# A change to a kernel

A Trainium2 kernel in raw Bass. Each change is traced through the code before it is run; then its result is given, and at the end why.

## The inputs

The reference program's inputs, by name, type and shape:

~~~text
x: float32 [2, 256, 512]
ctx_4096: float32 [2, 512, 512]
mask_1x1xSxS2_ff0: float32 [1, 1, 256, 512]
L0_xattn_x1_scale: float32 [1]
L0_xattn_x1_zp: float32 [1]
L0_xattn_x2_scale: float32 [1]
L0_xattn_x2_zp: float32 [1]
L0_ffn_w1: int32 [5504, 64]
L0_ffn_s1: float32 [11008]
L0_ffn_w2: int32 [5504, 64]
L0_ffn_s2: float32 [11008]
L0_ffn_w3: int32 [5504, 64]
L0_ffn_s3: float32 [11008]
L1_xattn_q_proj_w: float32 [4096, 512]
L1_xattn_k_proj_w: float32 [1024, 512]
L1_xattn_v_proj_w: float32 [1024, 512]
L1_xattn_o_proj_w: float32 [512, 4096]
L1_xattn_q_norm_w: float32 [128]
L1_xattn_k_norm_w: float32 [128]
L1_ffn_gate_w: float32 [8, 512]
L1_ffn_gate_b: float32 [8]
L1_ffn_expert_w: float32 [8, 512, 512]
L1_ffn_expert_b: float32 [8, 512]
~~~

## The kernel

This version passes the check below. Parts that the changes do not touch are left out, as marked.

~~~python
from contextlib import ExitStack
import concourse.bass as bass
from concourse import mybir
ALU = mybir.AluOpType
ACT = mybir.ActivationFunctionType
AX = mybir.AxisListType
F32 = mybir.dt.float32
F16 = mybir.dt.float16
BF16 = mybir.dt.bfloat16
I32 = mybir.dt.int32
P = 128
B, S, S2, D = 2, 256, 512, 512
T = B * S // P
C = D // P
KT = S2 // P
HEADS, KV, HD = 32, 8, 128
REP = HEADS // KV
G = KV * B
QT = S // P
GROUP = 64
HIDDEN = 1376
HT = -(-HIDDEN // P)
# ... lines 23 to 28 stand in the diff
O_SCALE = 16.0
ROUND = 12582912.0
MID = 128.0
BIG = 3.0e38
WV, WQ, WO, WE = 4, 6, 14, 22
ITEMS = 30
ITEM = 2048
FFN_INT, FFN_SC = 1024, 1536
def kernel_program(nc, x_in, stream, nat_in, ffn_int, ffn_scale, mask_in, small_in, shift_in, ident_in, bias_in, out):
    with ExitStack() as ctx:
# ... lines 39 to 45 left out
        x_res = at(0, T * D, F32).rearrange("p (t d) -> p t d", t=T)
        xn = at(8, T * D, F32).rearrange("p (t d) -> p t d", t=T)
        xT_hi = at(16, C * 512, F16).rearrange("p (c n) -> p c n", c=C)
        xT_lo = at(20, C * 512, F16).rearrange("p (c n) -> p c n", c=C)
        kT_hi = at(24, KV * B * S2, F16).rearrange("p (h n) -> p h n", h=KV)
        kT_lo = at(40, KV * B * S2, F16).rearrange("p (h n) -> p h n", h=KV)
        kT_flat = [at(24, KV * B * S2, F16), at(40, KV * B * S2, F16)]
# ... lines 53 to 60 left out
        wo_hi = [at(104 + 8 * s, ITEM, F16) for s in range(2)]
        wo_lo = [at(108 + 8 * s, ITEM, F16) for s in range(2)]
# ... lines 63 to 70 left out
        q2 = at(172, B * KT * D, BF16).rearrange("p (b k n) -> p b k n", b=B, k=KT)
        q1T = at(180, KT * 512, BF16).rearrange("p (k n) -> p k n", k=KT)
        k_unit = at(184, 2 * 512, F32).rearrange("p (s n) -> p s n", s=2)
# ... lines 74 to 76 left out
        cross = at(200, 2 * D, F32).rearrange("p (s n) -> p s n", s=2)
# ... lines 78 to 88 left out
        wq_hi = [at(188 + 8 * s, ITEM, F16) for s in range(2)]
        wq_lo = [at(192 + 8 * s, ITEM, F16) for s in range(2)]
        pT_hi = [at(188 + 8 * s, KT * 512, F16).rearrange("p (k n) -> p k n", k=KT) for s in range(2)]
        pT_lo = [at(192 + 8 * s, KT * 512, F16).rearrange("p (k n) -> p k n", k=KT) for s in range(2)]
        bias_f = at(24, D, F32)[0:EXPERTS, :]
        oneT = at(26, T * P, F16)[0:EXPERTS, :].rearrange("e (t n) -> e t n", t=T)
# ... lines 95 to 120 left out
        first = sb("first", [P, T], F32)
        onehot = sb("onehot", [P, T, EXPERTS], F32)
        onehot_s = sb("onehot_s", [P, T, EXPERTS], F32)
        bank = [ctx.enter_context(nc.psum_tensor(f"bank{i}", [P, 512], F32)) for i in range(8)]
# ... lines 125 to 127 left out
        nat_loaded = [sem(f"nat_loaded{b}") for b in range(B)]
        mask_loaded = sem("mask_loaded")
        bias_loaded = sem("bias_loaded")
# ... lines 131 to 134 left out
        dve_step = sem("dve_step")
        pool_step = sem("pool_step")
        cut_hi = sem("cut_hi")
        cut_lo = sem("cut_lo")
# ... lines 139 to 144 left out
        xT_cut_lo = sem("xT_cut_lo")
# ... lines 146 to 153 left out
        cross_used = sem("cross_used")
# ... lines 155 to 159 left out
        n_turned = sem("n_turned")
        n_hi = sem("n_hi")
        n_lo = sem("n_lo")
# ... lines 163 to 181 left out
        ffn_out = sem("ffn_out")
# ... lines 183 to 193 left out
        o_group = sem("o_group")
        o_out = sem("o_out")
        logits = sem("logits")
# ... lines 197 to 199 left out
        bias_out = sem("bias_out")
        bias_added = sem("bias_added")
        e_unit = sem("e_unit")
        e_added = sem("e_added")
        def wait(eng, s, count):
            if not (isinstance(count, int) and count <= 0):
                eng.wait_ge(s, count)
        def chunks(a):
            return a.rearrange("p (c n) -> p c n", c=C)
# ... lines 209 to 215 left out
        def _(sp):
            def load_item(r, slot):
                sp.wait_ge(cut_lo, 2 * C if isinstance(r, int) and r < 4 else C * (r - 1))
                sp.dma_start(ring[:, slot, :], stream[r]).then_inc(ring_in[slot], 16)
            def load_ffn(j, par):
                wait(sp, w2_scaled, j - 1)
# ... lines 222 to 230 left out
            sp.dma_start(x_res, x_in.rearrange("(t p) d -> p t d", p=P)).then_inc(x_loaded, 16)
# ... lines 232 to 249 left out
            sp.dma_start(bias_f, bias_in).then_inc(bias_loaded, 16)
# ... lines 251 to 253 left out
            for t in range(T):
                sp.wait_ge(e_added, T * (EXPERTS - 1) + t + 1)
                sp.dma_start(out[t * P:(t + 1) * P, :], x_res[:, t, :]).then_inc(out_stored, 16)
            sp.wait_ge(out_stored, 16 * T)
        @block.gpsimd
        def _(pool):
            steps = [0]
            def then(ins):
                steps[0] += 1
                ins.then_inc(pool_step, 1)
                pool.wait_ge(pool_step, steps[0])
            pool.wait_ge(cst_ready, 1)
            pool.wait_ge(ln_rstd, 1)
            for t in range(T):
                then(nc.gpsimd.tensor_scalar(xn[:, t, :], x_res[:, t, :], ln_mv[:, t, 0:1], ln_r[:, t:t + 1],
                                             ALU.subtract, ALU.mult))
                nc.gpsimd.tensor_scalar(xn[:, t, :], xn[:, t, :], cst[:, 0:1], small[:, 1:2],
                                        ALU.mult, ALU.add).then_inc(x_scaled, 1)
# ... lines 272 to 287 left out
            with pool.Fori(1, HT // 2) as m:
# ... lines 289 to 295 left out
            def normalise(k, u):
                pool.wait_ge(inverted, k + 1)
                nc.gpsimd.tensor_tensor(xn[:, u % 4, :], xn[:, u % 4, :],
                                        inv_p[:, u % 4:u % 4 + 1].broadcast_to([P, S2]),
                                        ALU.mult).then_inc(p_ready, 1)
            with pool.Fori(0, G) as g:
# ... lines 302 to 304 left out
        def _(act):
            def cut(r, par, target, scale, pieces=range(C)):
                for p in pieces:
                    if p == 0:
                        act.wait_ge(ring_in[par], 8 * (r - par))
                    nc.scalar.activation(target[:, p, :], chunks(ring[:, par, :])[:, p, :], ACT.Copy,
                                         scale=scale).then_inc(cut_hi, 1)
# ... lines 312 to 319 stand in the diff
                                         ACT.Copy).then_inc(xT_cut_hi, 1)
            def norm_square(n, par, square, source):
                act.wait_ge(n_proj, n + 1)
                wait(act, n_inv, n - 1)
                for h in range(REP):
                    nc.scalar.activation(square[:, par, h * HD:(h + 1) * HD], source[:, h * HD:(h + 1) * HD],
                                         ACT.Square, scale=1.0 / W_SCALE,
                                         accum_out=sumsq[:, par, h:h + 1]).then_inc(n_square, 1)
                act.wait_ge(n_square, REP * (n + 1))
                nc.scalar.activation(rms[:, par, :], sumsq[:, par, :], ACT.Sqrt, bias=eps[:],
                                     scale=1.0 / HD).then_inc(n_rms, 1)
            def norm_hi(n, par, target, weight):
                act.wait_ge(n_turned, n + 1)
                nc.scalar.activation(target, bank[2 + par][:].rearrange("p (h n) -> p h n", h=REP), ACT.Copy,
                                     scale=weight).then_inc(n_hi, 1)
            def first_cut(p):
                act.wait_ge(start_in[p], 32)
                for r in range(2):
                    nc.scalar.activation(cut_target(r)[0][:, p, :], chunks(ring[:, r, :])[:, p, :], ACT.Copy,
                                         scale=[1.0, W_SCALE][r]).then_inc(cut_hi, 1)
            for p in range(C):
                first_cut(p)
            def k_tail(half, i, par):
                norm_hi(8 * half + i, par, kT_hi[:, REP * half:REP * half + REP, bass.ds(i * P, P)], cst[:, 11:12])
# ... lines 344 to 349 left out
            def v_cut_piece(i):
                piece = bass.ds(i * 512, 512)
                nc.scalar.activation(wv_flat[0][:, piece], ring_flat[:, piece], ACT.Copy,
                                     scale=W_SCALE).then_inc(cut_hi, 1)
# ... lines 354 to 376 left out
            nc.scalar.activation(gate_hi[:], small[:, 24:56], ACT.Copy, scale=W_SCALE).then_inc(cst_ready, 1)
            for t in range(T):
                layer_norm_std(1, t, t + 1)
            def v_step(half, i, par):
                act.wait_ge(v_proj, 8 * half + i + 1)
                nc.scalar.activation(v_hi[:, REP * half:REP * half + REP, bass.ds(i * P, P)],
                                     bank[par][:].rearrange("p (h n) -> p h n", h=REP), ACT.Copy,
                                     scale=1.0 / W_SCALE).then_inc(v_cut_hi, 1)
            def w13_floats(j, par):
                act.wait_ge(w13_nibbles, j + 1)
                wait(act, w13_cut_lo, j - 1)
                nc.scalar.activation(w13_f[par], nib[:, 0:1024], ACT.Copy).then_inc(w13_float, 1)
            def w2_floats(j, par):
                act.wait_ge(w2_nibbles, j + 1)
                wait(act, w2_cut_lo, j - 1)
                nc.scalar.activation(w2_f[par], nib[:, 1024:1536], ACT.Copy).then_inc(w2_float, 1)
            def w13_hi_part(j, par):
                act.wait_ge(w13_scaled, j + 1)
                wait(act, ab_done, j - 1)
                nc.scalar.activation(w13_hi[par], w13_f[par], ACT.Copy, scale=W_SCALE).then_inc(w13_cut_hi, 1)
            def w2_hi_part(j, par):
                act.wait_ge(w2_scaled, j + 1)
                wait(act, ffn_tile, j - 1)
                nc.scalar.activation(w2_hi[par], w2_f[par], ACT.Copy, scale=W_SCALE).then_inc(w2_cut_hi, 1)
# ... lines 401 to 421 left out
            def q_cut(kv, par, pieces=range(C)):
                if 0 in pieces and not (isinstance(kv, int) and kv < 2):
                    act.wait_ge(n_proj, 16 + 4 * kv - 4)
                cut(WQ + kv, par, chunks(wq_hi[par]), W_SCALE, pieces)
            def ffn_step(j, par):
                weights_in(j, par)
                act.wait_ge(ab_done, j + 1)
                wait(act, h_ready, j - 1)
                nc.scalar.activation(xn[:, par, :], bank[2 * par][:], ACT.Silu, scale=1.0 / W_SCALE).then_inc(silu_a, 1)
                act.wait_ge(h_ready, j + 1)
                wait(act, ffn_tile, j - 1)
                nc.scalar.activation(h_hi[par], xn[:, 2 + par, :], ACT.Copy).then_inc(h_cut_hi, 1)
# ... lines 434 to 436 left out
            with act.Fori(1, 4) as m:
# ... lines 438 to 442 left out
                    q_cut(0, 0)
            def q_target(flat, kv, t):
                base = kv * (B * REP * S) + (t // QT) * (REP * S)
                return flat[:, bass.ds(base, REP * S)].rearrange("p (h n) -> p h n", h=REP)[
# ... lines 447 to 464 stand in the diff
                q_group(2 * m, 0)
                q_group(2 * m + 1, 1)
            q_group(6, 0)
# ... lines 468 to 476 stand in the diff
                                     scale=O_SCALE / P_SCALE).then_inc(o_hi, 1)
            def attend(g, u):
                k = 8 * g + u
                first, last = isinstance(g, int) and g == 0, isinstance(g, int) and g == G
                if not (first and u < 3) and not (last and u >= 3):
                    w = (u + 5) % 8
                    act.wait_ge(p_turned, k - 2)
                    if u >= 3:
                        wait(act, pv_done, 2 * g + w // 4 - 1)
                    else:
                        wait(act, pv_done, 2 * g - 2)
                    pair, h, qt = w // 4, w // 2 % 2, w % 2
                    nc.scalar.activation(pT_hi[pair][:, :, h * S + qt * P:h * S + (qt + 1) * P],
                                         bank[4 + w % 2][:].rearrange("p (k n) -> p k n", k=KT),
                                         ACT.Copy, scale=P_SCALE).then_inc(p_hi, 1)
                if not last:
                    act.wait_ge(masked, k + 1)
                    nc.scalar.activation(xn[:, u % 4, :], xn[:, u % 4, :], ACT.Exp, bias=nmax[:, u % 4:u % 4 + 1],
                                         scale=-1.0, accum_out=psum_p[:, u % 4:u % 4 + 1]).then_inc(exped, 1)
                if u == 0 and not (isinstance(g, int) and g < 2):
                    o_hi_part(2 * g - 3, 1)
                if u == 4 and not first:
                    o_hi_part(2 * g - 2, 0)
            for u in range(8):
# ... lines 501 to 508 stand in the diff
            for u in range(8):
                attend(G, u)
                if u >= C:
                    o_cut(1, 1, [u - C])
            o_hi_part(2 * G - 1, 1)
            def e_cut(j, par):
                wait(act, e_unit, T * (j - 1))
                cut(WE + j, par, chunks(wq_hi[par]), W_SCALE)
            with act.Fori(1, KV // 2) as m:
                o_cut(2 * m, 0)
# ... lines 519 to 527 stand in the diff
        @block.vector
        def _(dve):
            steps = [0]
            def then(ins):
                steps[0] += 1
                ins.then_inc(dve_step, 1)
                dve.wait_ge(dve_step, steps[0])
            def cut(c, par, hi, lo, scale, pieces=range(C)):
                for p in pieces:
                    dve.wait_ge(cut_hi, C * c + p + 1)
                    nc.vector.scalar_tensor_tensor(lo[:, p, :], chunks(ring[:, par, :])[:, p, :], scale,
                                                   hi[:, p, :], ALU.mult, ALU.subtract).then_inc(cut_lo, 1)
            def layer_norm_stats(t):
                then(nc.vector.bn_stats(ln_st[:, t, :], x_res[:, t, :]))
                nc.vector.bn_aggr(ln_mv[:, t, :], ln_st[:, t, :]).then_inc(ln_stats, 1)
            def layer_norm_out(stage, t):
                dve.wait_ge(ln_std, 1 + T * (stage - 1) + t + 1)
# ... lines 545 to 552 stand in the diff
                                            xT_hi[:, :, t * P:(t + 1) * P], ALU.subtract).then_inc(xT_cut_lo, 1)
            def norm_scale(n, par, unit, source):
                dve.wait_ge(n_rms, n + 1)
                nc.vector.reciprocal(inv_rms[:, par, :], rms[:, par, :]).then_inc(n_inv, 1)
                dve.wait_ge(n_inv, n + 1)
                wait(dve, n_turned, n - 1)
                nc.vector.scalar_tensor_tensor(
                    unit[:, par, :].rearrange("p (h n) -> p h n", h=REP),
                    source[:].rearrange("p (h n) -> p h n", h=REP), 1.0 / W_SCALE,
                    inv_rms[:, par, :].unsqueeze(2).broadcast_to([P, REP, HD]), ALU.mult,
                    ALU.mult).then_inc(n_unit, 1)
            def norm_lo(n, par, hi, lo, weight):
                dve.wait_ge(n_hi, n + 1)
                nc.vector.scalar_tensor_tensor(lo, bank[2 + par][:].rearrange("p (h n) -> p h n", h=REP), weight,
                                               hi, ALU.mult, ALU.subtract).then_inc(n_lo, 1)
            nc.vector.memset(ones_b[:], 1.0)
            nc.vector.memset(eps[:], EPS)
            for p in range(C):
                for r in range(2):
                    hi, lo = cut_target(r)
                    dve.wait_ge(cut_hi, 2 * p + r + 1)
                    nc.vector.scalar_tensor_tensor(lo[:, p, :], chunks(ring[:, r, :])[:, p, :], [1.0, W_SCALE][r],
                                                   hi[:, p, :], ALU.mult, ALU.subtract).then_inc(cut_lo, 1)
# ... lines 576 to 585 left out
            def v_cut_piece(i):
                piece = bass.ds(i * 512, 512)
                dve.wait_ge(cut_hi, C * WV + i + 1)
                nc.vector.scalar_tensor_tensor(wv_flat[1][:, piece], ring_flat[:, piece], W_SCALE,
                                               wv_flat[0][:, piece], ALU.mult, ALU.subtract).then_inc(cut_lo, 1)
            def quantise_tokens(t):
# ... lines 592 to 595 left out
                nc.vector.tensor_reduce(row_sum[:, t:t + 1], q1[:, t, :], AX.X, ALU.add).then_inc(q1_ready, 1)
            def quantise_context(b):
                dve.wait_ge(nat_scaled, b + 1)
                nc.vector.tensor_scalar(q2[:, b, :, :], chunks(nat[:, b, :]), ROUND, ROUND + MID,
                                        ALU.add, ALU.subtract).then_inc(q2_ready, 1)
# ... lines 601 to 620 left out
            def first_rstd():
# ... lines 622 to 626 left out
                nc.vector.tensor_tensor(ln_r[:], ln_r[:], first[:], ALU.mult).then_inc(ln_rstd, 1)
# ... lines 628 to 643 left out
            with dve.Fori(1, 3) as m:
# ... lines 645 to 657 left out
            then(nc.vector.tensor_scalar(row_term[:], row_sum[:], cst[:, 4:5], cst[:, 5:6], ALU.mult, ALU.add))
            for b in range(B):
                dve.wait_ge(col_sum, b + 1)
                then(nc.vector.tensor_scalar(col_term[:, b, :], bank[4 + b][:], cst[:, 3:4], None, ALU.mult))
# ... lines 662 to 668 stand in the diff
                    dve.wait_ge(cross_used, t + 1)
                    then(nc.vector.scalar_tensor_tensor(x_res[:, t, :], cross[:, t % 2, :], cst[:, 2:3],
                                                        x_res[:, t, :], ALU.mult, ALU.add))
                    layer_norm_stats(t)
                if t:
                    layer_norm_out(1, t - 1)
            def v_step(half, i, par):
                hs = slice(REP * half, REP * half + REP)
                dve.wait_ge(v_cut_hi, 8 * half + i + 1)
                nc.vector.scalar_tensor_tensor(v_lo[:, hs, bass.ds(i * P, P)],
                                               bank[par][:].rearrange("p (h n) -> p h n", h=REP), 1.0 / W_SCALE,
                                               v_hi[:, hs, bass.ds(i * P, P)], ALU.mult,
                                               ALU.subtract).then_inc(v_cut_lo, 1)
            def unpack_w13(j, par):
                dve.wait_ge(ffn_in[par], 16 * (j + 2 - par))
                wait(dve, w13_float, j)
                words = raw_int[par][:, 0:512].rearrange("p (m h) -> p m h", m=4)
                out13 = nib[:, 0:1024].rearrange("p (m b h) -> p m b h", m=4, b=2)
                for b in range(2):
                    ins = nc.vector.tensor_scalar(out13[:, :, b, :], words, shift[:, 4 + b:5 + b], 28,
                                                  ALU.logical_shift_left, ALU.arith_shift_right)
                ins.then_inc(w13_nibbles, 1)
            def unpack_w2(j, par):
                wait(dve, w2_float, j)
                out2 = nib[:, 1024:1536].rearrange("p (q r) -> p q r", r=4)
                for r in range(4):
                    ins = nc.vector.tensor_scalar(out2[:, :, r], raw_int[par][:, 512 + 128 * r:640 + 128 * r],
                                                  shift[:, r:r + 1], 28, ALU.logical_shift_left,
                                                  ALU.arith_shift_right)
                ins.then_inc(w2_nibbles, 1)
            def w13_lo_part(j, par):
                dve.wait_ge(w13_cut_hi, j + 1)
                nc.vector.scalar_tensor_tensor(w13_lo[par], w13_f[par], W_SCALE, w13_hi[par], ALU.mult,
                                               ALU.subtract).then_inc(w13_cut_lo, 1)
            def w2_lo_part(j, par):
                dve.wait_ge(w2_cut_hi, j + 1)
                nc.vector.scalar_tensor_tensor(w2_lo[par], w2_f[par], W_SCALE, w2_hi[par], ALU.mult,
                                               ALU.subtract).then_inc(w2_cut_lo, 1)
# ... lines 707 to 727 left out
            def q_cut(kv, par, pieces=range(C)):
                cut(WQ + kv, par, chunks(wq_hi[par]), chunks(wq_lo[par]), W_SCALE, pieces)
            def ffn_step(j, par):
                weights_in(j, par)
                dve.wait_ge(silu_a, j + 1)
                wait(dve, h_cut_lo, j - 1)
                nc.vector.scalar_tensor_tensor(xn[:, 2 + par, :], xn[:, par, :], 1.0 / W_SCALE,
                                               bank[2 * par + 1][:], ALU.mult, ALU.mult).then_inc(h_ready, 1)
                dve.wait_ge(h_cut_hi, j + 1)
                nc.vector.tensor_tensor(h_lo[par], xn[:, 2 + par, :], h_hi[par], ALU.subtract).then_inc(h_cut_lo, 1)
# ... lines 738 to 740 left out
            with dve.Fori(1, 4) as m:
                ffn_step(2 * m, 0)
                ffn_step(2 * m + 1, 1)
            for j in range(8, HT):
# ... lines 745 to 776 stand in the diff
                q_group(2 * m, 0)
                q_group(2 * m + 1, 1)
# ... lines 779 to 787 stand in the diff
                                               O_SCALE / P_SCALE, q_hi[:, bass.ds(m * 512, 512)], ALU.mult,
                                               ALU.subtract).then_inc(o_lo, 1)
            def attend(g, u):
                k = 8 * g + u
                first, last = isinstance(g, int) and g == 0, isinstance(g, int) and g == G
                if not (first and u < 2) and not (last and u > 1):
                    dve.wait_ge(exped, k - 1)
                    v = (u + 2) % 4
                    nc.vector.reciprocal(inv_p[:, v:v + 1], psum_p[:, v:v + 1]).then_inc(inverted, 1)
                if not last:
                    dve.wait_ge(scored, k + 1)
# ... lines 799 to 804 stand in the diff
                    dve.wait_ge(p_hi, k - 3)
                    cols = slice(h * S + qt * P, h * S + (qt + 1) * P)
                    nc.vector.scalar_tensor_tensor(pT_lo[pair][:, :, cols],
                                                   bank[4 + w % 2][:].rearrange("p (k n) -> p k n", k=KT), P_SCALE,
                                                   pT_hi[pair][:, :, cols], ALU.mult,
                                                   ALU.subtract).then_inc(p_lo, 1)
                if not last:
                    nc.vector.tensor_tensor_reduce(xn[:, u % 4, :], bank[u % 4][:], mask[:, u % 2, :], -1.0, BIG,
                                                   ALU.add, ALU.min, nmax[:, u % 4:u % 4 + 1]).then_inc(masked, 1)
                if u == 1 and not (isinstance(g, int) and g < 2):
                    o_lo_part(2 * g - 3, 1)
                if u == 5 and not first:
# ... lines 817 to 826 stand in the diff
            for u in range(8):
                attend(G, u)
                if u >= C:
                    o_cut(1, 1, [u - C])
            o_lo_part(2 * G - 1, 1)
            def e_cut(j, par):
                cut(WE + j, par, chunks(wq_hi[par]), chunks(wq_lo[par]), W_SCALE)
            with dve.Fori(1, KV // 2) as m:
                o_cut(2 * m, 0)
                o_cut(2 * m + 1, 1)
            e_cut(0, 0)
            e_cut(1, 1)
# ... lines 839 to 849 stand in the diff
            for t in range(T):
                then(nc.vector.tensor_scalar(cand[:, t, :], lg[:, t, :], top[:, t:t + 1], float(EXPERTS),
                                             ALU.is_lt, ALU.mult))
                then(nc.vector.tensor_tensor(cand[:, t, :], cand[:, t, :], index, ALU.add))
            then(nc.vector.tensor_reduce(first[:], cand[:], AX.X, ALU.min))
            for t in range(T):
# ... lines 856 to 886 stand in the diff
                n = 0
                for (w_hi, w_lo), (m_hi, m_lo) in pairs:
                    for w, m in ((w_hi, m_hi), (w_hi, m_lo), (w_lo, m_hi)):
                        mm = nc.tensor.matmul(out_ap, w, m, start=start and n == 0,
# ... lines 891 to 898 stand in the diff
                                                 ident[:])
                    mm.then_inc(xT_turned, 1)
            def norm_turn(n, par, unit):
                pe.wait_ge(n_unit, n + 1)
                wait(pe, n_lo, n - 1)
                for h in range(REP):
                    mm = nc.tensor.transpose(bank[2 + par][:, h * HD:(h + 1) * HD],
                                             unit[:, par, h * HD:(h + 1) * HD], ident[:])
                mm.then_inc(n_turned, 1)
            def kv_project(i, par, half, w_hi, w_lo):
                tile = bass.ds(i * P, P)
                return three(bank[par][:], [((cT_hi[:, c, tile], cT_lo[:, c, tile]),
                                             (w_hi[:, half, c * 512:(c + 1) * 512],
                                              w_lo[:, half, c * 512:(c + 1) * 512])) for c in range(C)])
            def k_step(half, i, par):
                n = 8 * half + i
                wait(pe, n_unit, n - 1)
                if isinstance(n, int) and n == 0:
                    for c in range(C):
                        pe.wait_ge(cut_lo, 2 * (c + 1))
                        mm = three(bank[0][:], [((cT_hi[:, c, 0:P], cT_lo[:, c, 0:P]),
# ... lines 920 to 922 left out
                    mm.then_inc(n_proj, 1)
                else:
                    kv_project(i, par, half, wk_hi, wk_lo).then_inc(n_proj, 1)
                if not (isinstance(n, int) and n < 2):
                    norm_turn(n - 2, par, k_unit)
# ... lines 928 to 931 left out
            pe.wait_ge(cut_lo, C * 3)
            with pe.Fori(2, 4) as m:
                for u in range(2):
                    k_step(0, 2 * m + u, u)
            pe.wait_ge(cut_lo, C * 4)
            with pe.Fori(0, 4) as m:
                for u in range(2):
                    k_step(1, 2 * m + u, u)
            norm_turn(14, 0, k_unit)
            def turn_q1(t):
                pe.wait_ge(q1_ready, t + 1)
                wait(pe, q1T_ready, t - 1)
                for c in range(KT):
# ... lines 945 to 975 stand in the diff
            turn_x(1)
            with pe.Fori(0, 2) as m:
                for u in range(4):
                    v_step(1, 4 * m + u, u)
            def ffn_ab(j, par):
                pe.wait_ge(w13_cut_lo, j + 1)
                wait(pe, h_ready, j - 1)
                for mat in range(2):
                    mm = three(bank[2 * par + mat][:],
                               [((w13_hi[par][:, (4 * mat + c) * P:(4 * mat + c + 1) * P],
                                  w13_lo[par][:, (4 * mat + c) * P:(4 * mat + c + 1) * P]),
                                 (xT_hi[:, c, :], xT_lo[:, c, :])) for c in range(C)])
                mm.then_inc(ab_done, 1)
            def ffn_down(j, par, start=False, stop=False):
                pe.wait_ge(h_cut_lo, j + 1)
                pe.wait_ge(w2_cut_lo, j + 1)
                for t in range(T):
                    tok = slice(t * P, (t + 1) * P)
                    mm = three(bank[4 + t][:], [((h_hi[par][:, tok], h_lo[par][:, tok]), (w2_hi[par], w2_lo[par]))],
                               start=start, stop=stop)
                    if stop:
                        mm.then_inc(ffn_out, 1)
                if not stop:
                    mm.then_inc(ffn_tile, 1)
            pe.wait_ge(xT_cut_lo, T)
# ... lines 1001 to 1004 left out
            with pe.Fori(1, HT // 2) as m:
                ffn_ab(2 * m, 0)
                ffn_down(2 * m - 1, 1)
                ffn_ab(2 * m + 1, 1)
                ffn_down(2 * m, 0)
# ... lines 1010 to 1021 stand in the diff
                                            (wq_hi[par][:, c * 512:(c + 1) * 512],
                                             wq_lo[par][:, c * 512:(c + 1) * 512])) for c in range(C)]
                          ).then_inc(n_proj, 1)
                    if not (isinstance(n, int) and n < 18):
                        norm_turn(n - 2, t % 2, xn[:, 0:2, :])
            q_group(0, 0)
            q_group(1, 1)
            with pe.Fori(1, KV // 2) as m:
# ... lines 1030 to 1037 stand in the diff
                if not last:
                    wait(pe, masked, k - 3)
                    h, qt = u // 2, u % 2
                    off = g * (REP * S) + h * S + qt * P
                    three(bank[u % 4][:], [((q_hi[:, bass.ds(off, P)], q_lo[:, bass.ds(off, P)]),
                                            (kT_flat[0][:, bass.ds(g * S2, S2)],
                                             kT_flat[1][:, bass.ds(g * S2, S2)]))]).then_inc(scored, 1)
                if not first:
                    pair, c = u // 4, u % 4
                    if c == 0:
                        pe.wait_ge(p_lo, 8 * g - 4 if pair == 0 else 8 * g)
                        wait(pe, o_lo, 2 * g - 3 + pair)
                    off = (g - 1) * S2 + c * P
                    mm = three(bank[6 + pair][:], [((v_flat[0][:, bass.ds(off, P)], v_flat[1][:, bass.ds(off, P)]),
                                                    (pT_hi[pair][:, c, :], pT_lo[pair][:, c, :]))],
                               start=(c == 0), stop=(c == KT - 1))
                    if c == KT - 1:
                        mm.then_inc(pv_done, 1)
                if not (first and u < 3) and not (last and u >= 3):
                    w = (u + 5) % 8
                    pe.wait_ge(p_ready, k - 2)
                    wait(pe, p_lo, k - 4)
                    for c in range(KT):
# ... lines 1061 to 1067 stand in the diff
            with pe.Fori(2, G) as g:
                for u in range(8):
                    attend(g, u)
            for u in range(8):
                attend(G, u)
            def o_step(kv, par, start=False, stop=False):
                pe.wait_ge(o_lo, 4 * kv + 4)
                pe.wait_ge(cut_lo, C * (WO + kv + 1))
                for t in range(T):
                    pairs = []
                    for h in range(REP):
                        off = kv * (B * REP * S) + (t // QT) * (REP * S) + h * S + (t % QT) * P
                        pairs.append(((q_hi[:, bass.ds(off, P)], q_lo[:, bass.ds(off, P)]),
                                      (wo_hi[par][:, h * D:(h + 1) * D], wo_lo[par][:, h * D:(h + 1) * D])))
                    mm = three(bank[t][:], pairs, start=start, stop=stop)
                    if stop:
                        mm.then_inc(o_out, 1)
                if not stop:
                    mm.then_inc(o_group, 1)
            pe.wait_ge(masked, 8 * G)
            o_step(0, 0, start=True)
            o_step(1, 1)
            with pe.Fori(1, KV // 2 - 1) as m:
                o_step(2 * m, 0)
# ... lines 1092 to 1130 stand in the diff
    return np.concatenate([a, pad]).reshape((HT, P) + a.shape[1:])
def kernel(**inputs):
    import numpy as np
    import concourse.bacc as bacc
# ... lines 1135 to 1138 left out
    order = np.arange(D).reshape(2, 2, 2, GROUP).transpose(0, 2, 1, 3).reshape(-1)
# ... lines 1140 to 1145 left out
    stream += [item(wq[:, 512 * g:512 * g + 512]) for g in range(KV)]
    stream += [item(wo[512 * g:512 * g + 512]) for g in range(KV)]
    stream += [item(a["L1_ffn_expert_w"][j].T[order][:, order]) for j in range(EXPERTS)]
# ... lines 1149 to 1161 left out
    part = np.arange(P)
# ... lines 1163 to 1184 left out
~~~

## The check

Each version is built for the chip and then run in the instruction-level simulator with its race detector on. The run must end, and the outputs must be finite and agree with the reference within bounds. A version can fail by a data race, a semaphore race, a deadlock, NaN or inf, wrong values, a read of memory that it has not written, or a refusal by the build. The simulator fills memory that was never written with NaN and refuses most reads of bytes that still belong to an earlier tile.

## Change 1, to the kernel above

~~~diff
--- before.py
+++ after.py
@@ -23,6 +23,8 @@
 EXPERTS = 8
 EPS = 1e-5
 Q_BANKS = [0, 1, 4, 5]
+E_BANKS = [[4, 5, 6, 7], [2, 3, 6, 7]]
+CROSS_BANKS = [6, 7, 2, 3]
 Q_PIECES = [[0, 1], [2], [3], []]
 W_SCALE = 64.0
 P_SCALE = 1024.0
@@ -312,8 +314,8 @@
             def layer_norm_std(stage, t0, t1):
                 act.wait_ge(ln_stats, T * stage + t1)
                 nc.scalar.activation(ln_sd[:, t0:t1], ln_mv[:, t0:t1, 1], ACT.Sqrt, bias=eps[:]).then_inc(ln_std, 1)
-            def turned_x(stage):
-                for t in range(T):
+            def turned_x(stage, tiles=range(T)):
+                for t in tiles:
                     act.wait_ge(xT_turned, T * (stage - 1) + t + 1)
                     nc.scalar.activation(xT_hi[:, :, t * P:(t + 1) * P],
                                          bank[4 + t][:].rearrange("p (c n) -> p c n", c=C),
@@ -447,18 +449,25 @@
                     :, :, (t % QT) * P:(t % QT + 1) * P]
             def q_tail(kv, t):
                 norm_hi(16 + 4 * kv + t, t % 2, q_target(q_hi, kv, t), cst[:, 10:11])
+            def o_cut(kv, par, pieces=range(C)):
+                wait(act, o_group, kv - 1)
+                cut(WO + kv, par, chunks(wo_hi[par]), W_SCALE, pieces)
             def q_group(kv, par):
                 for t in range(T):
-                    if not (isinstance(kv, int) and kv + 1 >= KV):
+                    if isinstance(kv, int) and kv + 1 >= KV:
+                        o_cut(0, 0, Q_PIECES[t])
+                    else:
                         q_cut(kv + 1, 1 - par, Q_PIECES[t])
                     norm_square(16 + 4 * kv + t, t % 2, xn[:, 2:4, :], bank[Q_BANKS[t]])
                     if t >= 2:
                         q_tail(kv, t - 2)
                     elif not (isinstance(kv, int) and kv == 0):
                         q_tail(kv - 1, T + t - 2)
-            for t in range(T):
-                layer_norm_std(2, t, t + 1)
-            turned_x(2)
+            for t in range(T + 1):
+                if t < T:
+                    layer_norm_std(2, t, t + 1)
+                if t:
+                    turned_x(2, [t - 1])
             q_group(0, 0)
             q_group(1, 1)
             with act.Fori(1, 3) as m:
@@ -468,9 +477,6 @@
             q_group(7, 1)
             q_tail(7, T - 2)
             q_tail(7, T - 1)
-            def o_cut(kv, par, pieces=range(C)):
-                wait(act, o_group, kv - 1)
-                cut(WO + kv, par, chunks(wo_hi[par]), W_SCALE, pieces)
             def o_hi_part(m, pair):
                 act.wait_ge(pv_done, m + 1)
                 nc.scalar.activation(q_hi[:, bass.ds(m * 512, 512)], bank[6 + pair][:], ACT.Copy,
@@ -501,8 +507,6 @@
                 attend(0, u)
             for u in range(8):
                 attend(1, u)
-                if u % 2 == 0:
-                    o_cut(0, 0, [u // 2])
             with act.Fori(2, G) as g:
                 for u in range(8):
                     attend(g, u)
@@ -519,9 +523,11 @@
                 o_cut(2 * m + 1, 1)
             e_cut(0, 0)
             e_cut(1, 1)
-            for t in range(T):
-                layer_norm_std(3, t, t + 1)
-            turned_x(3)
+            for t in range(T + 1):
+                if t < T:
+                    layer_norm_std(3, t, t + 1)
+                if t:
+                    turned_x(3, [t - 1])
             with act.Fori(1, EXPERTS // 2) as m:
                 e_cut(2 * m, 0)
                 e_cut(2 * m + 1, 1)
@@ -545,8 +551,8 @@
                 then(nc.vector.reciprocal(ln_r[:, t:t + 1], ln_sd[:, t:t + 1]))
                 nc.vector.tensor_scalar(xn[:, t, :], x_res[:, t, :], ln_mv[:, t, 0:1], ln_r[:, t:t + 1],
                                         ALU.subtract, ALU.mult).then_inc(xn_ready, 1)
-            def turned_x(stage):
-                for t in range(T):
+            def turned_x(stage, tiles=range(T)):
+                for t in tiles:
                     dve.wait_ge(xT_cut_hi, T * (stage - 1) + t + 1)
                     nc.vector.tensor_tensor(xT_lo[:, :, t * P:(t + 1) * P],
                                             bank[4 + t][:].rearrange("p (c n) -> p c n", c=C),
@@ -662,7 +668,7 @@
             for t in range(T + 1):
                 if t < T:
                     dve.wait_ge(cross_done, t + 1)
-                    ins = nc.vector.scalar_tensor_tensor(cross[:, t % 2, :], bank[6 + t % 2][:],
+                    ins = nc.vector.scalar_tensor_tensor(cross[:, t % 2, :], bank[CROSS_BANKS[t]][:],
                                                          row_term[:, t:t + 1], col_term[:, t // QT, :],
                                                          ALU.add, ALU.add)
                     ins.then_inc(cross_used, 1)
@@ -745,32 +751,37 @@
                 ffn_step(j, j % 2)
                 if j == 8:
                     q_cut(0, 0)
-            def residual(stage, done, per, banks, scale):
-                for t in range(T + 1):
+            def residual(stage, done, banks, scale):
+                for t in range(T + 2):
                     if t < T:
-                        dve.wait_ge(done, per + t)
+                        dve.wait_ge(done, t + 1)
                         then(nc.vector.scalar_tensor_tensor(x_res[:, t, :], banks[t][:], scale, x_res[:, t, :],
                                                             ALU.mult, ALU.add))
                         layer_norm_stats(t)
-                    if t:
+                    if 0 < t <= T:
                         layer_norm_out(stage, t - 1)
-            residual(2, ffn_out, 1, bank[4:8], 1.0 / W_SCALE)
+                    if t >= 2:
+                        turned_x(stage, [t - 2])
+            residual(2, ffn_out, bank[4:8], 1.0 / W_SCALE)
             def q_target(flat, kv, t):
                 base = kv * (B * REP * S) + (t // QT) * (REP * S)
                 return flat[:, bass.ds(base, REP * S)].rearrange("p (h n) -> p h n", h=REP)[
                     :, :, (t % QT) * P:(t % QT + 1) * P]
             def q_tail(kv, t):
                 norm_lo(16 + 4 * kv + t, t % 2, q_target(q_hi, kv, t), q_target(q_lo, kv, t), cst[:, 10:11])
+            def o_cut(kv, par, pieces=range(C)):
+                cut(WO + kv, par, chunks(wo_hi[par]), chunks(wo_lo[par]), W_SCALE, pieces)
             def q_group(kv, par):
                 for t in range(T):
-                    if not (isinstance(kv, int) and kv + 1 >= KV):
+                    if isinstance(kv, int) and kv + 1 >= KV:
+                        o_cut(0, 0, Q_PIECES[t])
+                    else:
                         q_cut(kv + 1, 1 - par, Q_PIECES[t])
                     norm_scale(16 + 4 * kv + t, t % 2, xn[:, 0:2, :], bank[Q_BANKS[t]])
                     if t >= 2:
                         q_tail(kv, t - 2)
                     elif not (isinstance(kv, int) and kv == 0):
                         q_tail(kv - 1, T + t - 2)
-            turned_x(2)
             q_group(0, 0)
             q_group(1, 1)
             with dve.Fori(1, 3) as m:
@@ -779,9 +790,6 @@
             q_group(6, 0)
             q_group(7, 1)
             q_tail(7, T - 2)
-            q_tail(7, T - 1)
-            def o_cut(kv, par, pieces=range(C)):
-                cut(WO + kv, par, chunks(wo_hi[par]), chunks(wo_lo[par]), W_SCALE, pieces)
             def o_lo_part(m, pair):
                 dve.wait_ge(o_hi, m + 1)
                 nc.vector.scalar_tensor_tensor(q_lo[:, bass.ds(m * 512, 512)], bank[6 + pair][:],
@@ -799,6 +807,8 @@
                     wait(dve, p_turned, k - 3)
                     if first and u == 0:
                         dve.wait_ge(mask_loaded, 16)
+                    if first and u < 2:
+                        dve.wait_ge(n_turned, 16 + T * KV - 1 + u)
                 if not (first and u < 4) and not (last and u >= 4):
                     w = (u + 4) % 8
                     pair, h, qt = w // 4, w // 2 % 2, w % 2
@@ -817,10 +827,10 @@
                     o_lo_part(2 * g - 2, 0)
             for u in range(8):
                 attend(0, u)
+                if u == 0:
+                    q_tail(7, T - 1)
             for u in range(8):
                 attend(1, u)
-                if u % 2 == 0:
-                    o_cut(0, 0, [u // 2])
             with dve.Fori(2, G) as g:
                 for u in range(8):
                     attend(g, u)
@@ -839,11 +849,14 @@
             dve.wait_ge(cst_ready, 2)
             then(nc.vector.scalar_tensor_tensor(gate_lo[:], small[:, 24:56], W_SCALE, gate_hi[:], ALU.mult,
                                                 ALU.subtract))
-            residual(3, o_out, 1, bank[0:4], 1.0 / (W_SCALE * O_SCALE))
-            turned_x(3)
+            residual(3, o_out, bank[0:4], 1.0 / (W_SCALE * O_SCALE))
+            bias_hl = [wo_hi[0][0:EXPERTS, 0:D], wo_lo[0][0:EXPERTS, 0:D]]
+            dve.wait_ge(bias_loaded, 16)
+            then(nc.vector.tensor_scalar(bias_hl[0], bias_f[:], W_SCALE, None, ALU.mult))
+            then(nc.vector.scalar_tensor_tensor(bias_hl[1], bias_f[:], W_SCALE, bias_hl[0], ALU.mult, ALU.subtract))
             gate_bias, index = small[:, 8:16], small[:, 16:24]
             for t in range(T):
-                dve.wait_ge(logits, T)
+                dve.wait_ge(logits, t + 1)
                 then(nc.vector.scalar_tensor_tensor(lg[:, t, :], bank[0][:, t * EXPERTS:(t + 1) * EXPERTS],
                                                     1.0 / W_SCALE, gate_bias, ALU.mult, ALU.add))
             then(nc.vector.tensor_reduce(top[:], lg[:], AX.X, ALU.max))
@@ -856,31 +869,31 @@
                 then(nc.vector.tensor_scalar(onehot[:, t, :], index, first[:, t:t + 1], None, ALU.is_equal))
                 nc.vector.tensor_scalar(onehot_s[:, t, :], onehot[:, t, :], 1.0 / W_SCALE, None,
                                         ALU.mult).then_inc(chosen, 1)
-            bias_hl = [wo_hi[0][0:EXPERTS, 0:D], wo_lo[0][0:EXPERTS, 0:D]]
-            dve.wait_ge(bias_loaded, 16)
-            then(nc.vector.tensor_scalar(bias_hl[0], bias_f[:], W_SCALE, None, ALU.mult))
-            then(nc.vector.scalar_tensor_tensor(bias_hl[1], bias_f[:], W_SCALE, bias_hl[0], ALU.mult, ALU.subtract))
             dve.wait_ge(choice_turned, 1)
             nc.vector.tensor_copy(oneT, bank[1][0:EXPERTS, :].rearrange("e (t n) -> e t n", t=T)).then_inc(
                 choice_T, 1)
-            for t in range(T):
-                dve.wait_ge(bias_out, t + 1)
-                nc.vector.scalar_tensor_tensor(x_res[:, t, :], bank[2 + t % 2][:], 1.0 / W_SCALE,
-                                               x_res[:, t, :], ALU.mult, ALU.add).then_inc(bias_added, 1)
-            dve.wait_ge(bias_added, T)
-            def expert(j, following=None):
+            def expert(j, par, following=None):
                 for t in range(T):
                     if t == 1 and following is not None:
                         e_cut(*following)
                     dve.wait_ge(e_unit, T * j + t + 1)
                     wait(dve, e_added, T * (j - 1) + t + 1)
-                    nc.vector.scalar_tensor_tensor(x_res[:, t, :], bank[4 + t][:], onehot_s[:, t, bass.ds(j, 1)],
-                                                   x_res[:, t, :], ALU.mult, ALU.add).then_inc(e_added, 1)
-            expert(0)
-            with dve.Fori(1, EXPERTS // 2) as m:
-                expert(2 * m - 1, (2 * m, 0))
-                expert(2 * m, (2 * m + 1, 1))
-            expert(EXPERTS - 1)
+                    nc.vector.scalar_tensor_tensor(x_res[:, t, :], bank[E_BANKS[par][t]][:],
+                                                   onehot_s[:, t, bass.ds(j, 1)], x_res[:, t, :], ALU.mult,
+                                                   ALU.add).then_inc(e_added, 1)
+            expert(0, 0)
+            expert(1, 1, (2, 0))
+            dve.wait_ge(e_added, 2 * T)
+            for t in range(T):
+                dve.wait_ge(bias_out, t + 1)
+                nc.vector.scalar_tensor_tensor(x_res[:, t, :], bank[t][:], 1.0 / W_SCALE,
+                                               x_res[:, t, :], ALU.mult, ALU.add).then_inc(bias_added, 1)
+            dve.wait_ge(bias_added, T)
+            with dve.Fori(1, EXPERTS // 2 - 1) as m:
+                expert(2 * m, 0, (2 * m + 1, 1))
+                expert(2 * m + 1, 1, (2 * m + 2, 0))
+            expert(EXPERTS - 2, 0, (EXPERTS - 1, 1))
+            expert(EXPERTS - 1, 1)
         @block.tensor
         def _(pe):
             def three(out_ap, pairs, start=True, stop=True):
@@ -891,8 +904,8 @@
                                               stop=stop and n == 3 * len(pairs) - 1, skip_group_check=True)
                         n += 1
                 return mm
-            def turn_x(stage):
-                for t in range(T):
+            def turn_x(stage, tiles=range(T)):
+                for t in tiles:
                     pe.wait_ge(xn_ready, T * (stage - 1) + t + 1)
                     for c in range(C):
                         mm = nc.tensor.transpose(bank[4 + t][:, c * P:(c + 1) * P], xn[:, t, c * P:(c + 1) * P],
@@ -945,31 +958,34 @@
                     mm = nc.tensor.transpose(bank[6 + t % 2][:].bitcast(BF16)[:, c * P:(c + 1) * P],
                                              q1[:, t, c * P:(c + 1) * P], ident_b[:])
                 mm.then_inc(q1_turned, 1)
-            turn_q1(0)
-            turn_q1(1)
-            norm_turn(15, 1, k_unit)
-            for b in range(B):
+            def sum_columns(b):
                 pe.wait_ge(q2_ready, b + 1)
                 for c in range(KT):
                     mm = nc.tensor.matmul(bank[4 + b][:], ones_b[:], q2[:, b, c, :], start=(c == 0),
                                           stop=(c == KT - 1))
                 mm.then_inc(col_sum, 1)
+            turn_q1(0)
+            turn_q1(1)
+            sum_columns(0)
+            norm_turn(15, 1, k_unit)
+            sum_columns(1)
             turn_q1(2)
             turn_q1(3)
             pe.wait_ge(q1T_ready, T)
+            pe.wait_ge(n_lo, 16)
             for t in range(T):
-                wait(pe, cross_used, t - 1)
                 for c in range(KT):
-                    mm = nc.tensor.matmul(bank[6 + t % 2][:], q1T[:, c, t * P:(t + 1) * P], q2[:, t // QT, c, :],
+                    mm = nc.tensor.matmul(bank[CROSS_BANKS[t]][:], q1T[:, c, t * P:(t + 1) * P], q2[:, t // QT, c, :],
                                           start=(c == 0), stop=(c == KT - 1))
                 mm.then_inc(cross_done, 1)
             def v_step(half, i, par):
                 n = 8 * half + i
                 wait(pe, v_cut_lo, n - 3)
                 kv_project(i, par, half, wv_hi, wv_lo).then_inc(v_proj, 1)
-            pe.wait_ge(n_lo, 16)
             pe.wait_ge(cut_lo, C * (WV + 2))
             for u in range(4):
+                if u == 2:
+                    pe.wait_ge(cross_used, T)
                 v_step(0, u, u)
             for u in range(4):
                 v_step(0, 4 + u, u)
@@ -1010,12 +1026,15 @@
             ffn_ab(HT - 1, 0)
             ffn_down(HT - 2, 1)
             ffn_down(HT - 1, 0, stop=True)
-            turn_x(2)
-            pe.wait_ge(xT_cut_lo, 2 * T)
+            def turn_ahead(stage, t):
+                turn_x(stage, [0, 1] if t == 0 else [t + 1] if t + 1 < T else [])
+                pe.wait_ge(xT_cut_lo, T * (stage - 1) + t + 1)
             def q_group(kv, par):
                 pe.wait_ge(cut_lo, C * (WQ + kv + 1))
                 for t in range(T):
                     n = 16 + 4 * kv + t
+                    if isinstance(kv, int) and kv == 0:
+                        turn_ahead(2, t)
                     wait(pe, n_unit, n - 3)
                     tok = slice(t * P, (t + 1) * P)
                     three(bank[Q_BANKS[t]][:], [((xT_hi[:, c, tok], xT_lo[:, c, tok]),
@@ -1030,8 +1049,6 @@
                 q_group(2 * m, 0)
                 q_group(2 * m + 1, 1)
             norm_turn(16 + 4 * KV - 2, 0, xn[:, 0:2, :])
-            norm_turn(16 + 4 * KV - 1, 1, xn[:, 0:2, :])
-            pe.wait_ge(n_lo, 16 + 4 * KV)
             def attend(g, u):
                 k = 8 * g + u
                 first, last = isinstance(g, int) and g == 0, isinstance(g, int) and g == G
@@ -1061,7 +1078,12 @@
                         mm = nc.tensor.transpose(bank[4 + w % 2][:, c * P:(c + 1) * P],
                                                  xn[:, w % 4, c * P:(c + 1) * P], ident[:])
                     mm.then_inc(p_turned, 1)
+            pe.wait_ge(n_lo, 16 + 4 * KV - 2)
             for u in range(8):
+                if u == 2:
+                    norm_turn(16 + 4 * KV - 1, 1, xn[:, 0:2, :])
+                if u in (2, 3):
+                    pe.wait_ge(n_lo, 16 + 4 * KV - 3 + u)
                 attend(0, u)
             for u in range(8):
                 attend(1, u)
@@ -1092,39 +1114,47 @@
                 o_step(2 * m + 1, 1)
             o_step(KV - 2, 0)
             o_step(KV - 1, 1, stop=True)
-            turn_x(3)
-            for t in range(T):
-                pe.wait_ge(xT_cut_lo, 3 * T + t + 1 - T)
+            def gate(t):
                 tok = slice(t * P, (t + 1) * P)
                 three(bank[0][:, t * EXPERTS:(t + 1) * EXPERTS],
                       [((xT_hi[:, c, tok], xT_lo[:, c, tok]),
                         (gate_hi[:, c * EXPERTS:(c + 1) * EXPERTS], gate_lo[:, c * EXPERTS:(c + 1) * EXPERTS]))
                        for c in range(C)]).then_inc(logits, 1)
-            def expert(j, par):
-                pe.wait_ge(cut_lo, C * (WE + j + 1))
-                for t in range(T):
-                    wait(pe, e_added, T * (j - 1) + t + 1)
-                    tok = slice(t * P, (t + 1) * P)
-                    three(bank[4 + t][:], [((xT_hi[:, c, tok], xT_lo[:, c, tok]),
-                                            (wq_hi[par][:, c * 512:(c + 1) * 512],
-                                             wq_lo[par][:, c * 512:(c + 1) * 512])) for c in range(C)]
-                          ).then_inc(e_unit, 1)
-            expert(0, 0)
+            def expert_tile(j, par, t):
+                if t == 0:
+                    pe.wait_ge(cut_lo, C * (WE + j + 1))
+                wait(pe, e_added, T * (j - (1 if t >= 2 else 2)) + t + 1)
+                tok = slice(t * P, (t + 1) * P)
+                three(bank[E_BANKS[par][t]][:], [((xT_hi[:, c, tok], xT_lo[:, c, tok]),
+                                                  (wq_hi[par][:, c * 512:(c + 1) * 512],
+                                                   wq_lo[par][:, c * 512:(c + 1) * 512])) for c in range(C)]
+                      ).then_inc(e_unit, 1)
+            for t in range(T):
+                turn_ahead(3, t)
+                gate(t)
+                expert_tile(0, 0, t)
+            expert_tile(1, 1, 0)
+            expert_tile(1, 1, 1)
             pe.wait_ge(chosen, T)
             for t in range(T):
                 mm = nc.tensor.transpose(bank[1][0:EXPERTS, t * P:(t + 1) * P], onehot[:, t, :], ident[:])
             mm.then_inc(choice_turned, 1)
+            expert_tile(1, 1, 2)
+            expert_tile(1, 1, 3)
             pe.wait_ge(choice_T, 1)
             for t in range(T):
-                wait(pe, bias_added, t - 1)
+                if t == 2:
+                    pe.wait_ge(e_added, T + 2)
                 for hl in range(2):
                     part = (wo_hi if hl == 0 else wo_lo)[0][0:EXPERTS, 0:D]
-                    mm = nc.tensor.matmul(bank[2 + t % 2][:], oneT[:, t, :], part, start=(hl == 0), stop=(hl == 1))
+                    mm = nc.tensor.matmul(bank[t][:], oneT[:, t, :], part, start=(hl == 0), stop=(hl == 1))
                 mm.then_inc(bias_out, 1)
-            expert(1, 1)
             with pe.Fori(1, EXPERTS // 2) as m:
-                expert(2 * m, 0)
-                expert(2 * m + 1, 1)
+                for t in range(T):
+                    expert_tile(2 * m, 0, t)
+                pe.wait_ge(bias_added, T)
+                for t in range(T):
+                    expert_tile(2 * m + 1, 1, t)
 def hidden_tiles(a):
     import numpy as np
     pad = np.zeros((HT * P - a.shape[0],) + a.shape[1:], a.dtype)
~~~

### Trace

**1. Inventory.**
- Constants: `E_BANKS`, `CROSS_BANKS`.
- ACT: `turned_x` takes tiles. `o_cut` of item 14 moves from `attend(1, u)` into `q_group` for kv=7. The stage 2 and 3 std and `turned_x` calls interleave.
- DVE: cross reads `CROSS_BANKS`. `residual` interleaves `turned_x`. `q_tail(7, 3)` moves behind `attend(0, 0)`, with `n_turned` waits added. The bias halves are made earlier. The logits wait goes from `T` to `t + 1`. The bias add moves behind expert 1, and the expert banks alternate.
- PE: `sum_columns` is split around `norm_turn(15)`. The `n_lo` 16 wait moves up, and `cross_used` is now waited on at v-step 2. `turn_ahead` is added, `norm_turn(47)` moves into the attention, and gate, experts, choice and bias are interleaved.

**2. Cross banks.** Tiles 0..3 go to banks 6, 7, 2, 3. Banks 6 and 7 last held `turn_q1(2)` and `turn_q1(3)`; `pe.wait_ge(q1T_ready, T)` covers them. Banks 2 and 3 held norms 14 and 15; `pe.wait_ge(n_lo, 16)` now stands before the loop. V-steps 0 and 1 use banks 0 and 1, whose k sources were read before `n_lo` 16. Steps 2 and 3 overwrite banks 2 and 3 after `cross_used` 4. Could `sum_columns(0)` ahead of `norm_turn(15)` block? That depends on where DVE quantises the context, which is in left-out lines, so nothing is concluded.

**3. Stage 2 pipeline.** T=4.
- DVE trips: t=0 residual 0; t=1 residual 1, out 0; t=2 residual 2, out 1, turned 0; t=3 residual 3, out 2, turned 1; t=4 out 3, turned 2; t=5 turned 3.
- ACT trips: std 0; std 1, turned 0; std 2, turned 1; std 3, turned 2; turned 3.
- PE: turn 0 and 1, wait `xT_cut_lo` 5, project; turn 2, wait 6; turn 3, wait 7; wait 8.

Is there a cycle? DVE out 1 needs `ln_std` from ACT trip 1, which comes before ACT waits for turned tile 0. Of these DVE trips, tile 0 needs only `xn_ready` from out 0. DVE turned 3 needs PE turn 3, which waits only for cut 6. No cycle appears.

Bank 4 is reused by projection t=2 after cut 7, and bank 5 by t=3 after cut 8. `norm_turn(16)` stands after turn 3, and DVE writes `xn[:, 0:2]` only after all four turned tiles. These accesses are ordered.

**4. Item 14.** `Q_PIECES` gives [0,1], [2], [3], []: four pieces, each once. ACT waits `ring_in[0]` at 8·14=112. Item 13 was cut in group 6, so item 14's load condition, `cut_lo` 52, is reachable. Counts run 57 to 60, and `o_step(0)` waits for 60. No printed user of the `wo_hi[0]` bytes lies between; other names there are left out.

**5. Norm 47 inside attention.** PE waits `n_lo` 46, then scores u=0 and u=1 into banks 0 and 1. At u=2 it turns norm 47 into bank 3 from `xn[:, 1, :]`, waits `n_lo` 47, and scores into bank 2. At u=3 it waits `n_lo` 48 before bank 3. DVE's write of `xn[:, 0, :]` waits `n_turned` 47, and of `xn[:, 1, :]` waits 48.

Does it hang? DVE does norm_lo(46), attend(0,0), then norm_lo(47), needing `n_hi` 48. ACT runs norm_hi(47) before its attention, and that needs `n_turned` 48. PE reaches that turn needing `n_unit` 48 and `n_lo` 46, both available. The chain ends.

**6. Stage 3 turns.** The pipeline is that of step 3, with `xT_cut_lo` 9..12. `gate(0)` writes bank 0 after `xn_ready` 9, hence after residual 0 has read it. `expert_tile(0,0,t)` writes bank 4+t after that tile's cut. `gate_lo` is complete before `residual(3)`.

**7. Logits.** Every gate writes one bank: `three(bank[0][:, t * EXPERTS:(t + 1) * EXPERTS], ...)`. The read of tile t is from the same `bank[0]`, now after `dve.wait_ge(logits, t + 1)`.

Is DVE late enough anyway? Its order is turned_x(3,[3]), giving `xT_cut_lo` 12; the bias wait; two `then` operations on bias halves; then logits. PE for t=3 waits `xT_cut_lo` 12 and only then runs `gate(3)`. So gate 3 starts after the last turned tile, and DVE's read of tile 0 starts after that same point, with `logits` 1 long met.

Nothing makes DVE's reads of tiles 0, 1 and 2 follow gate 3: they need 1, 2 and 3, and the fourth increment comes only when gate 3 ends. The reverse order has no line either: gate 3 waits on no semaphore raised by those reads. `bias_loaded` comes from a DMA; a hidden SP wait on `logits` could be imagined, but no printed line shows one.

**8. Does disjointness of columns help?** Gate 3 writes columns 24..31, while DVE reads 0..7, 8..15 and 16..23. All are in bank 0 on all 128 partitions, so all four quadrants are shared. The Trainium skill's PSUM page states that TensorE writing and VectorE reading one bank × quadrant together collide even at disjoint columns, and that guarding must go by bank. The old `dve.wait_ge(logits, T)` ordered every read behind all four gates, and that wait is gone.

**9. How close are they in time?** After turning tile 3, PE has gate 2 and `expert_tile(0,0,2)`, twelve 512-column matmuls, about 2.6 µs warm. DVE meanwhile waits for ACT's cut, makes its own, and runs two 512-column bias operations, also a few microseconds. The windows are near each other, and an ordering-based detector needs no overlap.

**10. Remaining places.**
- `bias_hl` in `wo_hi[0]`, `wo_lo[0]`: `o_out` 4 follows the last reader, `o_step(6, 0)`.
- Bias tiles in banks 0..3: bank 0 follows `chosen`, bank 1 follows `choice_T`, and banks 2 and 3 follow `e_added` 6, when expert 1's tiles 0 and 1 are added.
- Expert 3 in banks 2 and 3 waits `bias_added` 4.
- Banks 6 and 7, shared by both parities: the wait for j=1, t=2 is `e_added` 3; for j=2, t=2 it is 7. Each is the exact previous reader.
- DVE cuts run 2; then (3,4), (5,6), 7, in ACT's order. `e_cut(2)` needs `e_unit` 4, available.
- Expert loops cover 0..7 once, and the `out` waits match 29..32.

**11. Weighing.** Most moved waits have an exact replacement. The exception is the weakened `logits` wait, which leaves DVE reads of bank 0 unordered with gate 3's (and nothing later's) write to that bank. Values would probably be right without a collision, so the forecast is a PSUM bank conflict reported as a data race. The chance of passing rests on a detector that looks only at bytes or at actual overlap.

Verdict before the run: it fails with a data race (chance of passing: 20 in 100).

### Result

The version failed with a data race.

~~~text
PsumBankConflict: PSUM bank conflict (core 0): DVE READ(bank0) and the earlier PE WRITE(bank0) both use PSUM bank 0, partitions 0-31, and nothing orders them: the earlier instruction is PE instruction #3192 and engine DVE is only synchronized with PE instructions through #3156.
Prior Instruction I-5822 :  PE Matmult out=[dt.float32@bank0_set+24:[[512, 128], [1, 8]]] in=[dt.float16@gate_hi_set+24:[[32, 128], [1, 8]], dt.float16@arena_set+12160:[[104448, 128], [1, 128]]] start_tensor_calc=False stop_tensor_calc=True tile_size=(128, 128) tile_position=(0, 0)  update:S[logits]++1
Current Instruction I-2790 : DVE TensorScalarPtr wait:S[logits]>=1 out=[dt.float32@lg_set:[[32, 128], [1, 8]]] in=[dt.float32@bank0_set:[[512, 128], [1, 8]], 0.015625, dt.float32@small_set+8:[[56, 128], [1, 8]]] op0=AluOpType.mult reverse0=False op1=AluOpType.add reverse1=False apply_transpose=False is_tensor_scalar_addr=False is_scalar_tensor_tensor=True is_tensor_tensor_scan=False negate_second_output=False  update:S[dve_step]++1
~~~

## Trying a fix

Step 7 found it: the DVE read at `logits` >= 1 is unordered with gate 3's final matmul, PE #3192, at column 24. It missed gate 2, which likewise follows tile 3's turn and escapes reads 0 and 1. Every read must wait for all four gates.

~~~diff
--- before.py
+++ after.py
@@ -857,5 +857,5 @@
             gate_bias, index = small[:, 8:16], small[:, 16:24]
             for t in range(T):
-                dve.wait_ge(logits, t + 1)
+                dve.wait_ge(logits, T)
                 then(nc.vector.scalar_tensor_tensor(lg[:, t, :], bank[0][:, t * EXPERTS:(t + 1) * EXPERTS],
                                                     1.0 / W_SCALE, gate_bias, ALU.mult, ALU.add))
~~~

A wait for four puts every read of `bank[0]` behind all gate writes. It cannot hang: before gate 3, PE needs only the stage 3 cuts and item 22's cuts, all made by DVE before this wait. The bias matmul's reuse of bank 0 follows `chosen`. The chief risk is a later fault hidden so far; the recounted expert and bias waits show none, though some SP lines are left out. Chance of passing: 90 in 100.

The patched version passed the check.

The pass confirms that the wait for `T` cures the fault and that no later fault fails the check; the patched version was not run on a chip. It takes back one line of the change and leaves the rest. "PE needs only the stage 3 cuts and item 22's cuts" is too narrow: the turns also need `xn_ready`, likewise raised by DVE before this wait.

## Why change 1 failed

The Trainium skill's PSUM page gives the rule that decides: PE and DVE must be ordered per bank and quadrant, and disjoint columns do not help. Before the change, `dve.wait_ge(logits, T)` placed every read after all four gates.

The result on a chip could be wrong. That page gives `PSUM_COLLISION`, status 1004 and mostly wrong data for colliding readers if the accesses coincide. Whether they coincide here was not run.

The trace in hindsight. Step 7 decided it, by comparing the wait per tile with gate 3's write, and step 8 supplied the bank rule. Step 7 and the weighing in step 11 name only gate 3, which leaves the conflict understated, as the try notes. Step 3's claim that PE turn 3 "waits only for cut 6" is false: `turn_x` also waits there for `xn_ready` 8. DVE raises that in out 3, before turned 3, so the finding of no cycle stands.

The failing result settles step 7's doubt about a hidden wait, since the synchronization it reports stops short of gate 3. It also settles step 11's doubt about a detector that looks only at bytes, since the columns named are disjoint. Step 2 left the context quantising open on left-out lines; the patched version keeps that order and ends. Step 9's closeness in time is an estimate and was not timed.

To carry over. When a wait for all tiles is relaxed to a wait per tile, check whether the tiles share a PSUM bank and a quadrant: there the accesses of two different engines, such as PE's writes of later tiles and DVE's reads of earlier ones, must still be ordered, even at disjoint columns.
